# A change to a kernel

A Trainium2 kernel in raw Bass. Each change is traced through the code before it is run; then its result is given, and at the end why.

## The inputs

From the reference program:

~~~python
kernel_name = 'mk_seq_postln_d1_jaxref_r4_af8b33'
~~~

The reference program's inputs, by name, type and shape:

~~~text
L0_attn_x: float32 [8, 1024, 256]
L0_attn_Wq1: float32 [256, 256]
L0_attn_Wq2: float32 [256, 256]
L0_attn_Wk1: float32 [256, 256]
L0_attn_Wk2: float32 [256, 256]
L0_attn_Wv: float32 [512, 256]
L0_attn_Wc: float32 [256, 512]
L0_attn_gn_w: float32 [32]
L0_attn_gn_b: float32 [32]
L0_attn_gamma: float32 [32]
L0_attn_lq1: float32 [16, 1, 1]
L0_attn_lk1: float32 [16, 1, 1]
L0_attn_lq2: float32 [16, 1, 1]
L0_attn_lk2: float32 [16, 1, 1]
L0_ffn_wqkv: float32 [2, 256, 1536]
L0_ffn_q_scale: float32 [2, 64]
L0_ffn_k_scale: float32 [2, 64]
L0_ffn_wo: float32 [2, 512, 256]
L0_ffn_ln_g: float32 [2, 256]
L0_ffn_ln_b: float32 [2, 256]
L0_ffn_w1: float32 [2, 256, 1364]
L0_ffn_b1: float32 [2, 1364]
L0_ffn_w2: float32 [2, 682, 256]
L0_ffn_b2: float32 [2, 256]
~~~

## The kernel

This version passes the check below. Parts that the changes do not touch are left out, as marked.

~~~python
import math
from contextlib import ExitStack
import concourse.bass as bass
from concourse import mybir
F32 = mybir.dt.float32
F32R = mybir.dt.float32r
BF16 = mybir.dt.bfloat16
ALU = mybir.AluOpType
ACT = mybir.ActivationFunctionType
AX_X = mybir.AxisListType.X
P = 128
EPS = 1e-5
# ... lines 13 to 16 left out
VC = 2 * HS
# ... lines 18 to 24 left out
LAYERS = 2
LHEADS = 8
LD = 64
WIN = 8
HID = 682
HB = 6
HLAST = HID - (HB - 1) * P
HPAIR = 64 + HLAST
NORM_SHIFT = 10
def done(n):
    return n + START
def sent(n):
    return 16 * n + START
# ... lines 38 to 78 left out
def fbank(m, use):
    return 2 if (m + use) % 2 else 7
V_USE = (0, 5, 12, 18)
def score_cols(hp, n):
    return slice(hp % 2 * 256, hp % 2 * 256 + n)
# ... lines 84 to 88 left out
def program(nc, d, nb):
    assert nb % 2 == 0
    with ExitStack() as ctx:
        top = [nc.sbuf_base]
        places = {}
        def sb(name, shape, dt):
            n = 2 if dt == BF16 else 4
            for x in shape[1:]:
                n *= x
            at = (top[0] + 31) // 32 * 32
            top[0] = at + n
            places[name] = at
            return nc.alloc_sbuf_tensor_at(name, shape, dt, offset=at)
        def low_of(tile, name, shape):
            return nc.alloc_sbuf_tensor_at(name, shape, F32R, offset=places[tile])
        def over(tile, name, shape):
            return nc.alloc_sbuf_tensor_at(name, shape, F32, offset=places[tile])
        def sem(name):
            s = ctx.enter_context(nc.semaphore(name))
            counters.append(s)
            return s
        counters = []
        ps = ctx.enter_context(nc.psum_tensor("ps", [P, 8, 512], F32))
# ... lines 112 to 163 left out
        wql = low_of("wqkv0", "wql", [P, 2, 1536])
# ... lines 165 to 183 left out
        vt = sb("vt", [P, 2, 512], F32)
        ptw = sb("ptw", [P, 4, 4, P], F32)
        oth = sb("oth", [P, 4, 512], F32R)
        otl = sb("otl", [P, 4, 512], F32R)
        cn = sb("cn", [P, 2, 512], F32)
        sqf = sb("sqf", [P, 2, 512], F32)
        cnl = low_of("cn", "cnl", [P, 2, 512])
        cnh = low_of("sqf", "cnh", [P, 2, 512])
        both = sb("both", [P, 2, 512], F32)
        assert top[0] <= base_late, top[0]
        top[0] = base_late
        wo = sb("wo", [P, 4, 256], F32)
        wol = low_of("wo", "wol", [P, 4, 256])
        woh = sb("woh", [P, 4, 256], F32R)
        xh = sb("xh", [P, 2, 2, P], F32R)
        xl = sb("xl", [P, 2, 2, P], F32R)
        w1 = sb("w1", [P, 2, 2 * HB - 1, P], F32)
# ... lines 201 to 213 stand in the diff
        sqx = sb("sqx", [P, 2, 512], F32)
        wqkv = [wqkv0, over("xf", "wqkv1", [P, 2, 1536])]
        assert places["sqx"] + 4096 == places["xf"] + 12288
        rlx = sb("rlx", [P, 512], F32)
        assert top[0] <= nc.sbuf_top, top[0]
        const_ready = sem("const_ready")
        w_ready = sem("w_ready")
        x_ready = [sem(f"x_ready{i}") for i in range(4)]
        ident_ready = sem("ident_ready")
        lam_ready = sem("lam_ready")
        proj_full = sem("proj_full")
        high_done = sem("high_done")
        rest_done = sem("rest_done")
        mid_done = sem("mid_done")
        low_done = sem("low_done")
        v_done = sem("v_done")
        op_ready = [sem(f"op_ready{u}") for u in range(UNROLL)]
# ... lines 231 to 270 left out
        w2_ready = sem("w2_ready")
# ... lines 272 to 308 left out
        ssum_done = sem("ssum_done")
        fm_full = sem("fm_full")
        fc_done = sem("fc_done")
        fs_done = sem("fs_done")
        fv_full = sem("fv_full")
        fl_done = sem("fl_done")
        fr_done = sem("fr_done")
        fn_done = sem("fn_done")
        ch_done = sem("ch_done")
        cl_done = sem("cl_done")
        bw_full = sem("bw_full")
        b1_done = sem("b1_done")
        w1h_done = sem("w1h_done")
        w1l_done = sem("w1l_done")
        g_full = sem("g_full")
        gv_done = sem("gv_done")
        a_full = sem("a_full")
# ... lines 326 to 331 stand in the diff
        xf_sum = sem("xf_sum")
        xfc_sum = sem("xfc_sum")
        lm_full = sem("lm_full")
        lc_done = sem("lc_done")
        lq_done = sem("lq_done")
        lqc_sum = sem("lqc_sum")
        lvar_full = sem("lvar_full")
        ll_done = sem("ll_done")
        lr_done = sem("lr_done")
        last_done = sem("last_done")
        storedf = sem("storedf")
        TENSORS_A = 6
        ALL = nb * HEADS
        SLOTS_ALL = AHEAD + (ALL - 2) * SLOTS + 1
        ITER = nb * LAYERS
        LAST = ITER * WIN
        FIRST = 2 * nb * (LAYERS - 1)
# ... lines 349 to 351 left out
        def _(sp):
# ... lines 353 to 358 left out
            def load_x(b):
                for half in range(2):
                    if b >= 2:
                        sp.wait_ge(z_done, done((b - 2) * 4 + 2 * half + 2))
                    cols = slice(half * 512, half * 512 + 512)
                    sp.dma_start(xt[:, b % 2, :, cols], d["x"][b, :, :, cols].rearrange("c p t -> p c t")).then_inc(x_ready[b % 2 * 2 + half], 16)
            def store_x(b):
                for half in range(2):
                    cols = slice(half * 512, half * 512 + 512)
                    sp.wait_ge(norm_done, done(b * 2 + half + 1))
                    sp.dma_start(d["sx"][b, :, :, cols].rearrange("c p t -> p c t"), z[:, :, cols]).then_inc(stored[half], 16)
# ... lines 370 to 385 left out
            def values_out(g):
# ... lines 387 to 392 left out
                rows = slice(VC * (h % 4), VC * (h % 4 + 1))
                sp.dma_start(ya[rows, h // 4, :], wy[64:96, h % 2, :]).then_inc(y_ready[h % 2], 16)
                sp.dma_start(yb[rows, :], wy[96:128, h % 2, :]).then_inc(y_ready[h % 2], 16)
# ... lines 396 to 399 left out
            def load(lb, half):
# ... lines 401 to 403 left out
                if lb >= nb:
                    sp.wait_ge(storedb[half], sent(lb - nb + 1))
                sp.dma_start(xs[:, :, 1 + half * 512:513 + half * 512],
                             d["sx"][lb, :, :, half * 512:half * 512 + 512].rearrange("c p t -> p c t")).then_inc(xs_ready[half], 16)
            def load_second_phase():
                for u in range(UNROLL):
                    sp.wait_ge(op_ready[u], sent(12 * ALL // UNROLL))
                for half in range(2):
                    sp.wait_ge(stored[half], sent(1))
# ... lines 413 to 440 left out
            for half in range(2):
                sp.wait_ge(stored[half], sent(nb))
            def load_first(m):
                n = m - FIRST
                b, half = divmod(n, 2)
                if n:
                    sp.wait_ge(storedf, sent(n))
# ... lines 448 to 472 left out
            fill(b1, "b1", 0, b1_ready)
            fill(w2, "w2", 0, w2_ready)
# ... lines 475 to 479 left out
            for lb in range(ITER):
# ... lines 481 to 484 left out
                if lb == nb:
# ... lines 486 to 489 left out
                    sp.wait_ge(hh_done, done(lb * 2 * HB))
                    fill(w1, "w1", 1, w1_ready)
                    fill(b1, "b1", 1, b1_ready)
                if lb:
                    hand_over(2 * lb - 1)
                if lb == nb:
                    fill(w2, "w2", 1, w2_ready)
# ... lines 497 to 504 left out
            sp.wait_ge(storedf, sent(HALVES - FIRST))
        @block.tensor
        def _(pe):
            pe.wait_ge(w_ready, sent(TENSORS_A))
# ... lines 509 to 525 left out
            def project_qk(b, k, bank, kcs):
                c, n, half = k // 8, k % 8 // 2, k % 2
                if kcs[0] == 0:
                    pe.wait_ge(x_ready[b % 2 * 2 + half], sent(b // 2 + 1))
# ... lines 530 to 534 left out
            def project_v(b, n, bank, blocks):
                j, t = n // 2, n % 2
                if blocks[0] == 0:
                    pe.wait_ge(x_ready[b % 2 * 2 + t], sent(b // 2 + 1))
# ... lines 539 to 544 left out
            def project_out(b, n, bank, fs):
                oc, half = n % 2, n // 2
                for f in fs:
                    pe.wait_ge(yn_done, done(b * 4 + f + 1))
                    mmi = in_columns(bank, 0, 512, wc[:, f, oc * P:(oc + 1) * P],
# ... lines 550 to 588 left out
            def piece(g, k, slot):
                r, c0, w, _ = PIECES[k % 12]
                u, i = g % UNROLL, k // 12
                if k == 0:
                    pe.wait_ge(op_ready[u], sent((g - u) * 3 + 12))
# ... lines 594 to 602 left out
            def scores(g, kb, i):
                u = g % UNROLL
                if kb == 0:
                    if g:
                        extra_read(g - 1, i)
                    if i == 0:
                        pe.wait_ge(mrow_ready, sent(2 * g + 2))
# ... lines 610 to 706 left out
            def tail_out(n, f):
                b, oc, half = nb - 1, n % 2, n // 2
# ... lines 709 to 715 left out
                mmi = pe.matmul(ps[:, TAIL_BANK[n], :], wc[:, f, oc * P:(oc + 1) * P],
# ... lines 717 to 732 left out
            def project(W, n, bank, kc):
                cols = slice(n * 512, n * 512 + 512)
                if kc == 0 and W % (nb * WIN) == 0:
                    pe.wait_ge(wql_done, done(W // (nb * WIN) * 3 + n + 1))
                for i, (v, w) in enumerate(((xh, wqh), (xl, wqh), (xh, wql))):
                    mmi = pe.matmul(ps[:, bank, :], v[:, W % 2, kc, :], w[:, kc, cols],
# ... lines 739 to 753 left out
            def values(W, kc):
                m, c = half_of(W), W % 4
                if kc == 0:
# ... lines 757 to 771 left out
                    if m >= 0 and c == 3:
                        pe.wait_ge(hh_done, done(m * HB + 4))
                mmi = project(W, 2, fbank(m, V_USE[c]), kc)
# ... lines 775 to 793 left out
            def scores(W, hp):
# ... lines 795 to 803 left out
                for q in range(2):
                    rows = slice(64 * q, 64 * q + 64)
                    pe.matmul(ps[:, 4 + q, score_cols(hp, n)], qp[rows, hp, :],
                              kp[rows, hp, :, :].rearrange("p a k -> p (a k)")[:, 0:n], start=True, stop=True).then_inc(s_full, 1)
# ... lines 808 to 834 left out
            def attention_out(m, oc, fs, beside):
                if m < 0:
                    for f in fs:
                        tail_out(oc, f)
                    return
                if oc == 0 and fs[0] == 0:
# ... lines 841 to 844 left out
                if oc == 1 and fs[0] == 0:
# ... lines 846 to 849 left out
                cols = slice(oc * P, (oc + 1) * P)
                for f in fs:
                    for n, (w, v) in enumerate(((woh, oth), (woh, otl), (wol, oth))):
                        mmi = pe.matmul(ps[:, fbank(m, 1 + oc), :], w[:, f, cols], v[:, f, :],
# ... lines 854 to 856 left out
            def mean(m):
# ... lines 858 to 862 left out
                pe.matmul(ps[:, fbank(m, 3), :], mean_w[:], both[:, 0, :], start=True, stop=True).then_inc(fm_full, 1)
            def variance(m):
# ... lines 865 to 869 left out
                pe.matmul(ps[:, fbank(m, 4), :], mean_w[:], both[:, 1, :], start=True, stop=True).then_inc(fv_full, 1)
# ... lines 871 to 885 left out
            def weigh_bias(l):
                pe.wait_ge(lnp_ready, sent(l + 1))
                pe.wait_ge(w1_ready, sent(l + 1))
# ... lines 889 to 893 left out
            def inner(m, out, j, cols, kc, wait):
                if wait:
                    pe.wait_ge(ch_done, done(2 * m + kc + 1))
                pe.matmul(out, w1h[:, kc, j, cols], cnh[:, kc, :], start=kc == 0, stop=False)
                pe.matmul(out, w1l[:, kc, j, cols], cnh[:, kc, :], start=False, stop=False)
                if wait:
                    pe.wait_ge(cl_done, done(2 * m + kc + 1))
                return pe.matmul(out, w1h[:, kc, j, cols], cnl[:, kc, :], start=False, stop=kc == 1)
            def gate(m, j, beside, kcs=(0, 1)):
# ... lines 903 to 920 left out
                for kc in kcs:
                    if j < HB - 1:
                        mmi = inner(m, ps[:, fbank(m, 6 + j), :], j, slice(0, P), kc, j == 0)
                    else:
                        mmi = inner(m, ps[0:HPAIR, fbank(m, 6 + j), :], 2 * HB - 2, slice(0, HPAIR), kc, False)
                if kcs[-1] == 1:
                    mmi.then_inc(g_full, 1)
            def hidden(m, j, beside, kcs=(0, 1)):
                if m < 0:
                    if j == 0:
                        for kc in kcs:
                            tail_variance(1, kc)
                    return
                if kcs[0] == 1:
                    pass
                elif j == 0:
                    pe.wait_ge(gv_done, done(m * HB + 6))
                elif j == 1:
                    if beside:
                        pe.wait_ge(vt_done, done(4 * m + 7))
                else:
                    pe.wait_ge(hh_done, done(m * HB + j - 1))
                for kc in kcs:
                    mmi = inner(m, ps[:, fbank(m, 13 + j), :], HB - 1 + j, slice(0, P), kc, False)
                if kcs[-1] == 1:
                    mmi.then_inc(a_full, 1)
            def ffn_out(m, oc, js, beside):
# ... lines 948 to 961 stand in the diff
                m, c = half_of(W), W % 4
                if c == 0:
                    queries(W + 1, 0)
                    queries(W + 1, 1)
                    scores(W, 2)
                    scores(W, 3)
                    transpose_p(W, 0)
                    keys(W + 1, 0)
                    keys(W + 1, 1)
                    values(W, 0)
                    values(W, 1)
                    if W % (nb * WIN) == 4:
                        weigh_bias(W // (nb * WIN))
                    attention_out(m, 0, (0,), True)
                    transpose_p(W, 1)
                    attention_out(m, 0, (1,), True)
                    attention_out(m, 0, (2,), True)
# ... lines 979 to 1105 left out
            for oc in range(2):
                attention_out(m, oc, range(4), False)
# ... lines 1108 to 1115 left out
            for oc in range(2):
                ffn_out(m, oc, range(HB), False)
# ... lines 1118 to 1120 left out
        def _(act):
            act.wait_ge(w_ready, sent(TENSORS_A))
# ... lines 1123 to 1126 left out
            def high(b, k, bank):
                c, n, half = k // 8, k % 8 // 2, k % 2
                if b and k % 8 == 0:
                    for u in range(UNROLL):
                        last = (b - 1) * HEADS + 8 * c + 4 + u
                        act.wait_ge(op_ready[u], sent((last - u) * 3 + 12))
                act.wait_ge(proj_full, done(b * QKV_SLOTS + (k if k < 8 else k + 8) + 1))
                act.activation(part[:, 0, n, c, half * 512:half * 512 + 512], ps[:, bank, :], ACT.Copy).then_inc(high_done, 1)
            def middle(b, k):
                c, n, half = k // 8, k % 8 // 2, k % 2
                act.wait_ge(rest_done, done(b * 16 + k + 1))
                act.activation(part[:, 1, n, c, half * 512:half * 512 + 512], rest[:, k % 2, :], ACT.Copy).then_inc(mid_done, 1)
            def keep_v(b, n, bank):
# ... lines 1140 to 1143 left out
                act.activation(va[:, group % VGROUPS, 4 * t:4 * t + 4, :],
                               ps[:, bank, :].rearrange("p (k e) -> p k e", e=P), ACT.Copy).then_inc(v_done, 1)
# ... lines 1146 to 1167 left out
            def copy_out(g, half):
# ... lines 1169 to 1171 left out
                act.activation(ev[:, half * 512:half * 512 + 512], ps[:, 4 + half, :], ACT.Copy).then_inc(ev_done, 1)
# ... lines 1173 to 1213 left out
            def split_wqkv(l, n):
                if n == 0:
                    act.wait_ge(wq_ready[l], sent(1))
                if l and n == 0:
                    act.wait_ge(qk_full, done(nb * WIN))
                if l and n == 2:
                    act.wait_ge(v_full, done(nb * WIN))
                cols = slice(n * 512, n * 512 + 512)
                act.activation(wqh[:, :, cols], wqkv[l][:, :, cols], ACT.Copy).then_inc(wqh_done, 1)
            for g in range(ALL):
# ... lines 1224 to 1228 left out
                if g == ALL - 1:
                    split_wqkv(0, 0)
# ... lines 1231 to 1236 left out
                if g == ALL - 1:
                    split_wqkv(0, 1)
# ... lines 1239 to 1241 left out
                if g == ALL - 1:
                    split_wqkv(0, 2)
# ... lines 1244 to 1265 left out
            def values(W):
                act.wait_ge(v_full, done(W + 1))
                act.wait_ge(o_full, done(W * 4))
                act.activation(vt[:, W % 2, :], ps[:, fbank(half_of(W), V_USE[W % 4]), :], ACT.Copy).then_inc(vt_done, 1)
            def place_q(W):
# ... lines 1271 to 1273 left out
                act.activation(qp[:, :, :], ps[:, 3, :].rearrange("p (a k) -> p a k", a=4), ACT.Copy).then_inc(t_read, 1)
            def place_k(W):
# ... lines 1276 to 1278 left out
                act.activation(kp[:, :, W % 2, :], ps[:, 3, :].rearrange("p (a k) -> p a k", a=4), ACT.Copy).then_inc(t_read, 1)
# ... lines 1280 to 1286 left out
            def place_p(W, hp):
# ... lines 1288 to 1290 left out
                act.activation(ptw[:, hp, :, :].rearrange("p (q a) k -> p q a k", q=2)[:, :, 0:n, :],
                               ps[:, 3, :].rearrange("p (q a k) -> p q a k", q=2, a=2)[:, :, 0:n, :],
                               ACT.Copy).then_inc(t_read, 1)
            def split_wo(l):
                act.wait_ge(wo_ready, sent(l + 1))
                act.activation(woh[:, :, :], wo[:, :, :], ACT.Copy).then_inc(woh_done, 1)
            def heads_high(W):
# ... lines 1298 to 1301 left out
                act.activation(oth[:, :, c * P:(c + 1) * P], ps[:, 6, :].rearrange("p (a q) -> p a q", a=4),
                               ACT.Copy).then_inc(oh_done, 1)
# ... lines 1304 to 1311 left out
            def inverse_deviation(m):
# ... lines 1313 to 1318 left out
                act.activation(rlf[:, :], ps[:, fbank(m, 4), :], ACT.Ln, bias=eps_c[:, 0:1]).then_inc(fl_done, 1)
                act.wait_ge(fl_done, done(m + 1))
                act.activation(rlf[:, :], rlf[:, :], ACT.Exp, scale=-0.5).then_inc(fr_done, 1)
            def inputs_high(m):
                if m < 0:
                    return
                for kc in range(2):
                    act.wait_ge(fn_done, done(2 * m + kc + 1))
                    act.activation(cnh[:, kc, :], cn[:, kc, :], ACT.Copy).then_inc(ch_done, 1)
            def split_w1(l):
                act.wait_ge(lnp_ready, sent(l + 1))
                act.wait_ge(w1_ready, sent(l + 1))
                for kc in range(2):
                    act.activation(w1h[:, kc, :, :], w1[:, kc, :, :], ACT.Copy, scale=lnp[:, 0, kc:kc + 1]).then_inc(w1h_done, 1)
            def final_squares(m):
                n = m - FIRST
                if n < 0:
                    return
                act.wait_ge(lc_done, done(n + 1))
                act.wait_ge(lqc_sum, done(n))
                act.activation(sqx[:, :, :], xf[:, :, :], ACT.Square).then_inc(lq_done, 1)
            def final_inverse(m):
                n = m - FIRST
                if n < 0:
                    return
                act.wait_ge(lvar_full, done(n + 1))
                act.wait_ge(last_done, done(n))
                act.activation(rlx[:, :], ps[:, 6, :], ACT.Ln, bias=eps_c[:, 0:1]).then_inc(ll_done, 1)
                act.wait_ge(ll_done, done(n + 1))
                act.activation(rlx[:, :], rlx[:, :], ACT.Exp, scale=-0.5).then_inc(lr_done, 1)
            def gate_out(m, j):
                if m < 0:
# ... lines 1351 to 1357 stand in the diff
                                   bias=b1[:, j:j + 1]).then_inc(gv_done, 1)
                else:
                    act.activation(gb_[0:HPAIR, j, :], ps[0:HPAIR, fbank(m, 6 + j), :], ACT.Identity,
                                   bias=b1[0:HPAIR, 2 * HB - 2:2 * HB - 1]).then_inc(gv_done, 1)
            def gelu_table(m):
                if m >= 0:
                    act.preload_act_table_set("gelu_and_others")
            def gelu(m, j):
                if m < 0:
                    return
                act.wait_ge(gv_done, done(m * HB + j + 1))
                if j < HB - 1:
# ... lines 1370 to 1375 stand in the diff
            def attend(W):
                m, c = half_of(W), W % 4
                if c == 0:
                    exps(W, 0)
                    exps(W, 1)
                    place_p(W, 0)
                    exps(W, 2)
                    exps(W, 3)
                    squares(W + 1)
                    values(W)
                    place_p(W, 1)
                    inverse_norms(W + 1)
                    place_p(W, 2)
                    place_p(W, 3)
                    if W % (nb * WIN) == 4:
                        split_w1(W // (nb * WIN))
                    place_q(W + 1)
# ... lines 1393 to 1395 left out
                elif c == 1:
# ... lines 1397 to 1399 left out
                    place_p(W, 0)
                    squares(W + 1)
                    inputs_high(m)
                    inverse_norms(W + 1)
                    values(W)
                    place_p(W, 1)
                    exps(W, 2)
                    gate_out(m, 0)
                    gate_out(m, 1)
                    exps(W, 3)
                    place_p(W, 2)
                    gate_out(m, 2)
                    place_p(W, 3)
                    gate_out(m, 3)
                    place_q(W + 1)
                    place_k(W + 1)
                    heads_high(W)
# ... lines 1417 to 1422 stand in the diff
                    exps(W, 0)
                    exps(W, 1)
                    squares(W + 1)
                    final_inverse(m - 1)
                    place_p(W, 0)
                    values(W)
                    inverse_norms(W + 1)
                    gelu_table(m)
                    gelu(m, 0)
                    gelu(m, 1)
                    gelu(m, 2)
                    gelu(m, 3)
                    gelu(m, 4)
                    gelu(m, 5)
# ... lines 1437 to 1448 stand in the diff
                    if m < 0:
                        log_variance(nb - 1, 1, TAIL_VAR[1])
                        inverse_deviation_z(nb - 1, 1)
# ... lines 1452 to 1457 stand in the diff
                    inverse_norms(W + 1)
                    values(W)
                    place_p(W, 1)
                    exps(W, 3)
                    place_p(W, 2)
                    place_p(W, 3)
                    place_q(W + 1)
                    place_k(W + 1)
                    heads_high(W)
                    if W % (nb * WIN) == 3:
                        split_wo(W // (nb * WIN))
                    if W == nb * WIN - 1:
                        split_wqkv(1, 2)
            squares(0)
            inverse_norms(0)
            over_time(nb * 4 - 1)
            place_q(0)
            place_k(0)
            for W in range(LAST):
                attend(W)
            m = half_of(LAST)
            final_squares(m - 1)
            squared_deviations(m)
            final_inverse(m - 1)
            inverse_deviation(m)
            inputs_high(m)
            for j in range(HB):
                gate_out(m, j)
            gelu_table(m)
# ... lines 1487 to 1492 stand in the diff
        def _(dve):
            dve.memset(mc[:, :, :, :], NEG).then_inc(const_ready, 1)
            dve.memset(kt[96:128, :, :, :], -1.0).then_inc(const_ready, 1)
            dve.wait_ge(w_ready, sent(TENSORS_A))
            dve.tensor_copy(ident_b[:], identf[:]).then_inc(ident_ready, 1)
            dve.tensor_tensor(lam_t[:, :, :], lam_in[:, 0:2, :], lam_in[:, 2:4, :], ALU.mult).then_inc(lam_ready, 1)
            dve.wait_ge(lam_ready, done(2))
            dve.tensor_scalar(lam_t[:, :, :], lam_t[:, :, :], 1.0, None, ALU.add).then_inc(lam_ready, 1)
            dve.wait_ge(lam_ready, done(3))
            dve.reciprocal(lam_t[:, :, :], lam_t[:, :, :]).then_inc(lam_ready, 1)
            dve.wait_ge(lam_ready, done(4))
            dve.tensor_tensor(lam_t[:, 0, :], lam_t[:, 1, :], lam_t[:, 0, :], ALU.subtract).then_inc(lam_ready, 1)
            dve.wait_ge(lam_ready, done(5))
            dve.tensor_scalar(nlam[:, :, :], lam_t[:, 0, :].unsqueeze(2).broadcast_to([P, HEADS, VC]),
                              -LAMBDA_INIT, None, ALU.add).then_inc(lam_ready, 1)
            dve.tensor_tensor(gsc[:, :], gnp[:, 0:2], gnp[:, 2:3].broadcast_to([P, 2]), ALU.mult).then_inc(lam_ready, 1)
            dve.wait_ge(lam_ready, done(7))
            dve.tensor_scalar(gsc[:, :], gsc[:, :], 1.0 - LAMBDA_INIT, None, ALU.mult).then_inc(lam_ready, 1)
            dve.wait_ge(lam_ready, done(8))
            dve.wait_ge(const_ready, done(8))
            def residual(b, k, bank):
# ... lines 1514 to 1519 left out
                dve.tensor_tensor(rest[:, k % 2, :], ps[:, bank, :], part[:, 0, n, c, half * 512:half * 512 + 512],
                                  ALU.subtract).then_inc(rest_done, 1)
            def add_x(b, n, bank):
                oc, cols = n % 2, slice(n // 2 * 512, n // 2 * 512 + 512)
                dve.wait_ge(out_full, done(b * 4 + n + 1))
                if b:
                    dve.wait_ge(stored[n // 2], sent(b))
                dve.tensor_tensor(z[:, oc, cols], ps[:, bank, :], xt[:, b % 2, oc, cols], ALU.add).then_inc(z_done, 1)
            def centre_z(b, half, bank):
                zh = z[:, :, half * 512:half * 512 + 512]
                dve.wait_ge(mean_full, done(b * 2 + half + 1))
                dve.tensor_tensor(zh, zh, ps[:, bank, :].unsqueeze(1).broadcast_to([P, 2, 512]),
                                  ALU.subtract).then_inc(cen_done, 1)
            def divide_z(b, half):
                zh = z[:, :, half * 512:half * 512 + 512]
                dve.wait_ge(rs_done, done(b * 2 + half + 1))
                dve.tensor_tensor(zh, zh, rla[:, half, :].unsqueeze(1).broadcast_to([P, 2, 512]), ALU.mult).then_inc(norm_done, 1)
# ... lines 1537 to 1552 left out
            def two_parts(g, slot):
# ... lines 1554 to 1558 left out
                dve.tensor_tensor(nm[:, 1, :, :], mm[:, :, :], nm[:, 0, :, :], ALU.subtract).then_inc(nm_done, 1)
            def copy_maxima(g, slot):
                dve.wait_ge(max_full, done(slot + 1))
                if g:
                    dve.wait_ge(mrow_ready, sent(2 * g))
                dve.tensor_copy(mt[:, :], psb[0:32, bank_of(slot), 0:P]).then_inc(max_free, 1)
            def normalise_head(g):
                dve.wait_ge(rb_done, done(g + 1))
                if g >= 2:
                    dve.wait_ge(y_ready[g % 2], sent(g - g % 2))
                dve.tensor_tensor(wy[64:128, g % 2, :], ev[0:64, :], rb, ALU.mult).then_inc(wy_done, 1)
            def sum_group(J):
                for p in range(2):
                    dve.wait_ge(y_ready[p], sent(4 * J + 4))
# ... lines 1573 to 1579 left out
            def over_time(J):
                j = J % 4
                of = slice(j, j + 1)
                dve.wait_ge(gr_done, done(J + 1))
                dve.tensor_scalar(ga[:, of], gl[:, of], gsc[:, 0:1], None, ALU.mult).then_inc(ga_done, 1)
                dve.wait_ge(ga_done, done(J + 1))
                dve.tensor_tensor(gb[:, of], mv[:, of, 0], ga[:, of], ALU.mult).then_inc(gt_done, 1)
                dve.wait_ge(gt_done, done(J + 1))
                dve.tensor_scalar(gb[:, of], gb[:, of], -1.0, gsc[:, 1:2], ALU.mult, ALU.add).then_inc(gb_done, 1)
                dve.wait_ge(gb_done, done(J + 1))
                dve.tensor_scalar(ya[:, j, :], ya[:, j, :], ga[:, of], gb[:, of], ALU.mult, ALU.add).then_inc(yn_done, 1)
# ... lines 1591 to 1646 left out
            def scale_table(l, lo, n):
                t = tab[:, lo:lo + n, :, :].rearrange("p w a e -> p w (a e)")
                s = scl[:, l, :, :].rearrange("p a e -> p (a e)")
                dve.tensor_tensor(t, t, s.unsqueeze(1).broadcast_to([P, n, 4 * LD]), ALU.mult).then_inc(tab_done, 1)
            dve.wait_ge(tab_ready, sent(2))
# ... lines 1652 to 1654 left out
            def norms(W):
# ... lines 1656 to 1661 left out
                dve.tensor_scalar(rn[:, :], rn[:, :], 1e-24, float(2 ** (2 * NORM_SHIFT)),
                                  ALU.max, ALU.mult).then_inc(ssc_done, 1)
            def rotate_own(W):
# ... lines 1665 to 1674 left out
                dve.tensor_tensor(ra[:, :, :, :], src, t[:, :, 0:1, :].broadcast_to([P, 2, LHEADS, LD]),
                                  ALU.mult).then_inc(ra_done, 1)
            def rotate_other(W):
# ... lines 1678 to 1683 left out
                for lo, frm in ((0, 32), (32, 0)):
                    dve.tensor_tensor(rr[:, :, :, lo:lo + 32], src[:, :, :, frm:frm + 32],
                                      t[:, :, 1:2, lo:lo + 32].broadcast_to([P, 2, LHEADS, 32]),
                                      ALU.mult).then_inc(ra_done, 1)
            def combine(W):
# ... lines 1689 to 1696 left out
                dve.tensor_tensor(r3, r3, nt[:, :].unsqueeze(2).broadcast_to([P, 2 * LHEADS, LD]),
                                  ALU.mult).then_inc(rot_done, 1)
# ... lines 1699 to 1707 left out
            def normalise(W, hp):
# ... lines 1709 to 1712 left out
                dve.tensor_tensor(sm[:, hp, :, 0:n], sm[:, hp, :, 0:n],
                                  sumw[:, hp, :].unsqueeze(2).broadcast_to([P, 2, n]), ALU.mult).then_inc(p_ready, 1)
            def heads_out(W):
                if W < 0:
                    return
                cols = slice(W % 4 * P, W % 4 * P + P)
                dve.wait_ge(oh_done, done(W + 1))
                dve.tensor_tensor(otl[:, :, cols], ps[:, 6, :].rearrange("p (a q) -> p a q", a=4), oth[:, :, cols],
                                  ALU.subtract).then_inc(o_read, 1)
            def residual(m, oc):
                if m < 0:
                    add_x(nb - 1, oc, TAIL_BANK[oc])
                    return
                if m == 0 and oc == 0:
                    dve.wait_ge(edge_ready, done(1))
                at = slice(1 + m % 2 * 512, 513 + m % 2 * 512)
                dve.wait_ge(wo_full, done(2 * m + oc + 1))
                dve.tensor_tensor(xm[:, oc, at], ps[:, fbank(m, 1 + oc), :], xs[:, oc, at], ALU.add).then_inc(xm_done, 1)
            def centre(m):
# ... lines 1732 to 1737 left out
                for kc in range(2):
                    dve.tensor_tensor(cn[:, kc, :], xm[:, kc, at - kc:at - kc + 512], ps[:, fbank(m, 3), :],
                                      ALU.subtract).then_inc(fc_done, 1)
            def divide(m):
# ... lines 1742 to 1745 left out
                for kc in range(2):
                    dve.tensor_tensor(cn[:, kc, :], cn[:, kc, :], rlf[:, :], ALU.mult).then_inc(fn_done, 1)
            def add_bias(l):
                dve.wait_ge(b1_ready, sent(l + 1))
                dve.wait_ge(bw_full, done(l + 1))
                dve.tensor_tensor(b1[:, :], ps[:, 6, 0:2 * HB - 1], b1[:, :], ALU.add).then_inc(b1_done, 1)
            def split_w1(l):
                for kc in range(2):
                    dve.wait_ge(w1h_done, done(2 * l + kc + 1))
                    dve.scalar_tensor_tensor(w1l[:, kc, :, :], w1[:, kc, :, :], lnp[:, 0, kc:kc + 1], w1h[:, kc, :, :],
                                             ALU.mult, ALU.subtract).then_inc(w1l_done, 1)
            def final_add(m):
# ... lines 1758 to 1760 left out
                dve.wait_ge(xo_done, done(2 * m + 2))
                dve.wait_ge(xf_ready, sent(n + 1))
                dve.tensor_tensor(xf[:, :, :], xo[:, :, :], xf[:, :, :], ALU.add).then_inc(xf_sum, 1)
            def final_centre(m):
                n = m - FIRST
                if n < 0:
                    return
                dve.wait_ge(lm_full, done(n + 1))
                dve.tensor_tensor(xf[:, :, :], xf[:, :, :], ps[:, 6, :].unsqueeze(1).broadcast_to([P, 2, 512]),
                                  ALU.subtract).then_inc(lc_done, 1)
            def final_normalise(m):
                n = m - FIRST
                if n < 0:
                    return
                dve.wait_ge(lr_done, done(n + 1))
                dve.tensor_tensor(xf[:, :, :], xf[:, :, :], rlx[:, :].unsqueeze(1).broadcast_to([P, 2, 512]),
                                  ALU.mult).then_inc(last_done, 1)
# ... lines 1778 to 1792 stand in the diff
                lb, half = divmod(m, 2)
                if oc == 0:
                    dve.wait_ge(b2_ready, sent(m // (2 * nb) + 1))
                    if m <= FIRST:
                        dve.wait_ge(storedb[1 - half], sent((m + 1) // 2))
                    else:
                        dve.wait_ge(xf_sum, done(m - FIRST))
                dve.wait_ge(w2_full, done(2 * m + oc + 1))
                dve.scalar_tensor_tensor(xo[:, oc, :], ps[:, fbank(m, 19 + oc), :], b2[:, oc:oc + 1],
                                         xm[:, oc, 1 + half * 512:513 + half * 512], ALU.add, ALU.add).then_inc(xo_done, 1)
            def attend(W):
                m, c = half_of(W), W % 4
                if c == 0:
                    largest(W, 0)
                    largest(W, 1)
                    heads_out(W - 1)
                    normalise(W, 0)
# ... lines 1810 to 1847 left out
                elif c == 2:
# ... lines 1849 to 1868 left out
                    if W == nb * WIN - 2 or W == nb * WIN + 2:
                        n = W // (nb * WIN)
                        dve.wait_ge(tab_ready, sent(3 + n))
# ... lines 1872 to 1919 left out
        def _(pool):
# ... lines 1921 to 1931 left out
            def low_parts(b, k):
                c, n, half = k // 8, k % 8 // 2, k % 2
                pool.wait_ge(mid_done, done(b * 16 + k + 1))
                pool.tensor_tensor(part[:, 2, n, c, half * 512:half * 512 + 512], rest[:, k % 2, :],
                                   part[:, 1, n, c, half * 512:half * 512 + 512], ALU.subtract).then_inc(low_done, 1)
            def place_values(g):
# ... lines 1938 to 1943 left out
                pool.tensor_tensor(vs[:, g % 2, :, :], v, nlam[:, h:h + 1, :].broadcast_to([P, 8, VC]),
                                   ALU.mult).then_inc(vs_ready, 1)
# ... lines 1946 to 1954 left out
            def window_step(kb):
                if kb == 1:
                    for u in range(UNROLL):
                        pool.wait_ge(op_ready[u], sent(12 * ALL // UNROLL))
# ... lines 1959 to 1974 left out
            def split_wqkv(l, n):
                cols = slice(n * 512, n * 512 + 512)
                pool.wait_ge(wqh_done, done(l * 3 + n + 1))
                pool.tensor_tensor(wql[:, :, cols], wqkv[l][:, :, cols], wqh[:, :, cols], ALU.subtract).then_inc(wql_done, 1)
            for g in range(ALL):
                for kb in range(8):
# ... lines 1981 to 1990 left out
                    if g == ALL - 1 and kb in (2, 4, 6):
                        split_wqkv(0, kb // 2 - 1)
            def combine(W):
                pool.wait_ge(rn_done, done(W + 1))
                pool.wait_ge(rot_done, done(W))
                pool.tensor_tensor(nt[:, :], rn2[:, :], rn2[:, :], ALU.mult).then_inc(nt_done, 1)
                pool.wait_ge(nt_done, done(W * 4 + 1))
                pool.tensor_tensor(nt[:, :], nt[:, :], rn[:, :], ALU.mult).then_inc(nt_done, 1)
                pool.wait_ge(nt_done, done(W * 4 + 2))
                pool.tensor_scalar(nt[:, :], nt[:, :], -0.5, 1.5, ALU.mult, ALU.add).then_inc(nt_done, 1)
                pool.wait_ge(nt_done, done(W * 4 + 3))
                pool.tensor_tensor(nt[:, :], nt[:, :], rn2[:, :], ALU.mult).then_inc(nt_done, 1)
            def sum_channels(m):
                at = 1 + m % 2 * 512
                pool.wait_ge(xm_done, done(2 * m + 2))
                pool.wait_ge(fm_full, done(m))
                pool.tensor_tensor(both[:, 0, :], xm[:, 0, at:at + 512], xm[:, 1, at - 1:at + 511], ALU.add).then_inc(xsum_done, 1)
            def sum_squares(m):
                pool.wait_ge(fs_done, done(m + 1))
                pool.wait_ge(fv_full, done(m))
                pool.tensor_tensor(both[:, 1, :], sqf[:, 0, :], sqf[:, 1, :], ALU.add).then_inc(ssum_done, 1)
            def inputs_low(m):
# ... lines 2013 to 2018 stand in the diff
                    return
                pool.wait_ge(xf_sum, done(n + 1))
                pool.wait_ge(lm_full, done(n))
                pool.tensor_tensor(bothf[:, 0, :], xf[:, 0, :], xf[:, 1, :], ALU.add).then_inc(xfc_sum, 1)
            def final_sum_squares(m):
                n = m - FIRST
                if n < 0:
                    return
                pool.wait_ge(lq_done, done(n + 1))
                pool.wait_ge(lvar_full, done(n))
                pool.tensor_tensor(bothf[:, 1, :], sqx[:, 0, :], sqx[:, 1, :], ALU.add).then_inc(lqc_sum, 1)
            def split_wo(l):
                pool.wait_ge(woh_done, done(l + 1))
                pool.tensor_tensor(wol[:, :, :], wo[:, :, :], woh[:, :, :], ALU.subtract).then_inc(wol_done, 1)
            def split_x(W):
                if W >= LAST:
                    return
                lb, w = divmod(W, WIN)
                if w % 4 == 0:
                    pool.wait_ge(xs_ready[w // 4], sent(lb + 1))
                if W >= 2:
                    pool.wait_ge(v_full, done(W - 1))
                for kc in range(2):
                    at = w * P + 1 - kc
                    i = pool.tensor_copy(xh[:, W % 2, kc, :], xs[:, kc, at:at + P])
                i.then_inc(xh_done, 1)
                pool.wait_ge(xh_done, done(W + 1))
                for kc in range(2):
                    at = w * P + 1 - kc
                    i = pool.tensor_tensor(xl[:, W % 2, kc, :], xs[:, kc, at:at + P], xh[:, W % 2, kc, :], ALU.subtract)
                i.then_inc(xl_done, 1)
            pool.wait_ge(z_done, done((nb - 1) * 4))
            pool.wait_ge(k2_ready, done(3))
            split_x(0)
            split_x(1)
            combine(0)
            for W in range(LAST):
                m = half_of(W)
                if m >= 0 and W % 4 == 1:
                    inputs_low(m)
# ... lines 2059 to 2069 stand in the diff
                    pool.memset(xm[:, :, 0:1], 0.0).then_inc(edge_ready, 1)
                if W % (nb * WIN) == 3:
                    split_wo(W // (nb * WIN))
                if m >= 0 and W % 4 == 0:
                    final_channels(m - 1)
                    sum_channels(m)
# ... lines 2076 to 2087 stand in the diff
    f = np.float32
    n = WIN * P
    half = np.arange(0, LD, 2, dtype=f)
    inv = f(1.0) / f(10000.0) ** (half / f(LD))
    t = np.arange(n, dtype=f)
    ang = t[:, None] * inv[None, :]
    base = (half + f(0.4 * LD)) / f(1.4 * LD)
    decay = base[None, :].astype(f) ** ((t - n // 2) / f(64.0))[:, None]
    cos, sin = np.cos(ang), np.sin(ang)
    up = f(2.0 ** NORM_SHIFT)
    rows = [np.concatenate([cos, cos], 1) * np.concatenate([decay, decay], 1) * f(8.0) * up,
            np.concatenate([-sin, sin], 1) * np.concatenate([decay, decay], 1) * f(8.0) * up,
            np.concatenate([cos, cos], 1) / np.concatenate([decay, decay], 1) * up,
            np.concatenate([-sin, sin], 1) / np.concatenate([decay, decay], 1) * up]
    tab = np.stack(rows, 1).astype(f)
    return tab.reshape(WIN, P, 4, LD).transpose(1, 0, 2, 3)
def layouts(inp):
    import numpy as np
    f = {k.removeprefix("L0_"): np.asarray(v) for k, v in inp.items()}
    out = {}
    nb = f["attn_x"].shape[0]
# ... lines 2109 to 2125 left out
    tiles[..., 2 * HB - 2, 0:HLAST] = w1[:, :, :, 0, last:]
    tiles[..., 2 * HB - 2, 64:HPAIR] = w1[:, :, :, 1, last:]
    out["w1"] = flat(tiles.transpose(0, 2, 1, 3, 4))
    w2 = np.pad(f["ffn_w2"], [(0, 0), (0, HB * P - HID), (0, 0)])
    out["w2"] = flat(w2.reshape(LAYERS, HB, P, 256).transpose(0, 2, 1, 3))
    b1 = f["ffn_b1"].reshape(LAYERS, 2, HID)
    bias = np.zeros((LAYERS, 2 * HB - 1, P), np.float32)
    bias[:, 0:HB - 1] = b1[:, 1, :last].reshape(LAYERS, HB - 1, P)
    bias[:, HB - 1:2 * HB - 2] = b1[:, 0, :last].reshape(LAYERS, HB - 1, P)
    bias[:, 2 * HB - 2, 0:HLAST] = b1[:, 0, last:]
    bias[:, 2 * HB - 2, 64:HPAIR] = b1[:, 1, last:]
    out["b1"] = flat(bias.transpose(0, 2, 1))
# ... lines 2138 to 2145 left out
_INS = ["x", "wqk", "wv", "wc", "gnp", "lam", "identf", "wqkv", "wo", "w1", "w2", "b1", "b2", "lnp", "scl", "tabc"]
# ... lines 2147 to 2153 left out
    nb = laid["x"].shape[0]
# ... lines 2155 to 2164 left out
~~~

## The check

Each version is built for the chip and then run in the instruction-level simulator with its race detector on. The run must end, and the outputs must be finite and agree with the reference within bounds. A version can fail by a data race, a semaphore race, a deadlock, NaN or inf, wrong values, a read of memory that it has not written, or a refusal by the build. The simulator fills memory that was never written with NaN and refuses most reads of bytes that still belong to an earlier tile.

## Change 1, to the kernel above

~~~diff
--- before.py
+++ after.py
@@ -201,13 +201,16 @@
         w1l = low_of("w1", "w1l", [P, 2, 2 * HB - 1, P])
         w1h = sb("w1h", [P, 2, 2 * HB - 1, P], F32R)
         w2 = sb("w2", [P, HB, 256], F32)
+        w2l = low_of("w2", "w2l", [P, HB, 256])
+        w2h = sb("w2h", [P, HB, 256], F32R)
         lnp = sb("lnp", [P, 2, 2], F32)
         b1 = sb("b1", [P, 2 * HB - 1], F32)
         b2 = sb("b2", [P, 2], F32)
         xm = sb("xm", [P, 2, 1025], F32)
         gb_ = sb("gates", [P, HB, 512], F32)
         glast = sb("glast", [HLAST, 512], F32)
-        hh = sb("hh", [P, HB, 512], F32)
+        hhl = low_of("gates", "hhl", [P, HB, 512])
+        hhh = sb("hhh", [P, HB, 512], F32R)
         xo = sb("xo", [P, 2, 512], F32)
         xf = sb("xf", [P, 2, 512], F32)
         bothf = sb("bothf", [P, 2, 512], F32)
@@ -326,6 +329,10 @@
         ge_done = sem("ge_done")
         hh_done = sem("hh_done")
         w2_full = sem("w2_full")
+        hhh_done = sem("hhh_done")
+        hhl_done = sem("hhl_done")
+        w2h_done = sem("w2h_done")
+        w2l_done = sem("w2l_done")
         xo_done = sem("xo_done")
         storedb = [sem(f"storedb{h}") for h in range(2)]
         xf_ready = sem("xf_ready")
@@ -948,14 +955,17 @@
                 if m < 0:
                     return
                 if oc == 0 and js[0] == 0:
-                    pe.wait_ge(w2_ready, sent(m // (2 * nb) + 1))
-                    pe.wait_ge(hh_done, done(m * HB + 6))
+                    pe.wait_ge(w2l_done, done(m // (2 * nb) + 1))
                 if oc == 1 and js[0] == 0 and beside:
                     pe.wait_ge(vt_done, done(4 * m + 8))
                 for j in js:
                     rows = slice(0, P if j < HB - 1 else HLAST)
-                    mmi = pe.matmul(ps[:, fbank(m, 19 + oc), :], w2[rows, j, oc * P:(oc + 1) * P], hh[rows, j, :],
-                                    start=j == 0, stop=j == HB - 1)
+                    out, cols = ps[:, fbank(m, 19 + oc), :], slice(oc * P, (oc + 1) * P)
+                    if oc == 0:
+                        pe.wait_ge(hhl_done, done(m * HB + j + 1))
+                    pe.matmul(out, w2h[rows, j, cols], hhh[rows, j, :], start=j == 0, stop=False)
+                    pe.matmul(out, w2l[rows, j, cols], hhh[rows, j, :], start=False, stop=False)
+                    mmi = pe.matmul(out, w2h[rows, j, cols], hhl[rows, j, :], start=False, stop=j == HB - 1)
                 if js[-1] == HB - 1:
                     mmi.then_inc(w2_full, 1)
             def attend(W):
@@ -1351,7 +1361,7 @@
                     return
                 if j == 0:
                     act.wait_ge(b1_done, done(m // (2 * nb) + 1))
-                    act.wait_ge(hh_done, done(m * HB))
+                    act.wait_ge(w2_full, done(2 * m))
                 act.wait_ge(g_full, done(m * HB + j + 1))
                 if j < HB - 1:
                     act.activation(gb_[:, j, :], ps[:, fbank(m, 6 + j), :], ACT.Identity,
@@ -1370,6 +1380,15 @@
                     act.activation(gb_[:, j, :], gb_[:, j, :], ACT.Gelu).then_inc(ge_done, 1)
                 else:
                     act.activation(glast[:, :], gb_[64:HPAIR, j, :], ACT.Gelu).then_inc(ge_done, 1)
+            def inner_high(m, j):
+                if m < 0:
+                    return
+                rows = slice(0, P if j < HB - 1 else HLAST)
+                act.wait_ge(hh_done, done(m * HB + j + 1))
+                act.activation(hhh[rows, j, :], gb_[rows, j, :], ACT.Copy).then_inc(hhh_done, 1)
+            def split_w2(l):
+                act.wait_ge(w2_ready, sent(l + 1))
+                act.activation(w2h[:, :, :], w2[:, :, :], ACT.Copy).then_inc(w2h_done, 1)
             def exp_table(m):
                 if m >= 0:
                     act.preload_act_table_set("natural_log_exp_and_others")
@@ -1417,6 +1436,8 @@
                     gate_out(m, 4)
                     gate_out(m, 5)
                     final_squares(m - 1)
+                    if W % (nb * WIN) == 5:
+                        split_w2(W // (nb * WIN))
                     if m < 0:
                         squares_z(nb - 1, 1)
                 elif c == 2:
@@ -1437,12 +1458,17 @@
                     exp_table(m)
                     exps(W, 2)
                     exps(W, 3)
+                    inner_high(m, 0)
                     place_p(W, 1)
+                    inner_high(m, 1)
+                    inner_high(m, 2)
                     place_p(W, 2)
                     place_p(W, 3)
                     place_q(W + 1)
                     place_k(W + 1)
                     heads_high(W)
+                    inner_high(m, 3)
+                    inner_high(m, 4)
                     if W == nb * WIN - 2:
                         split_wqkv(1, 0)
                         split_wqkv(1, 1)
@@ -1452,6 +1478,7 @@
                 else:
                     exps(W, 0)
                     exps(W, 1)
+                    inner_high(m, 5)
                     exps(W, 2)
                     place_p(W, 0)
                     squares(W + 1)
@@ -1487,6 +1514,8 @@
             for j in range(HB):
                 gelu(m, j)
             exp_table(m)
+            for j in range(HB):
+                inner_high(m, j)
             final_squares(m)
             final_inverse(m)
         @block.vector
@@ -1778,15 +1807,13 @@
             def gated(m, j):
                 if m < 0:
                     return
-                if j == 0:
-                    dve.wait_ge(w2_full, done(2 * m))
                 dve.wait_ge(ge_done, done(m * HB + j + 1))
                 if j < HB - 1:
                     dve.wait_ge(a_full, done(m * (HB - 1) + j + 1))
-                    dve.scalar_tensor_tensor(hh[:, j, :], ps[:, fbank(m, 13 + j), :], b1[:, HB - 1 + j:HB + j], gb_[:, j, :],
+                    dve.scalar_tensor_tensor(gb_[:, j, :], ps[:, fbank(m, 13 + j), :], b1[:, HB - 1 + j:HB + j], gb_[:, j, :],
                                              ALU.add, ALU.mult).then_inc(hh_done, 1)
                 else:
-                    dve.tensor_tensor(hh[0:HLAST, j, :], gb_[0:HLAST, j, :], glast[:, :], ALU.mult).then_inc(hh_done, 1)
+                    dve.tensor_tensor(gb_[0:HLAST, j, :], gb_[0:HLAST, j, :], glast[:, :], ALU.mult).then_inc(hh_done, 1)
             def output(m, oc):
                 if m < 0:
                     return
@@ -2013,6 +2040,15 @@
                 for kc in range(2):
                     pool.wait_ge(ch_done, done(2 * m + kc + 1))
                     pool.tensor_tensor(cnl[:, kc, :], cn[:, kc, :], cnh[:, kc, :], ALU.subtract).then_inc(cl_done, 1)
+            def inner_low(m, j):
+                if m < 0:
+                    return
+                rows = slice(0, P if j < HB - 1 else HLAST)
+                pool.wait_ge(hhh_done, done(m * HB + j + 1))
+                pool.tensor_tensor(hhl[rows, j, :], gb_[rows, j, :], hhh[rows, j, :], ALU.subtract).then_inc(hhl_done, 1)
+            def split_w2(l):
+                pool.wait_ge(w2h_done, done(l + 1))
+                pool.tensor_tensor(w2l[:, :, :], w2[:, :, :], w2h[:, :, :], ALU.subtract).then_inc(w2l_done, 1)
             def final_channels(m):
                 n = m - FIRST
                 if n < 0:
@@ -2059,11 +2095,6 @@
                 if W + 1 < LAST:
                     combine(W + 1)
                 split_x(W + 2)
-                if W == nb * WIN - 2:
-                    split_wqkv(1, 0)
-                    split_wqkv(1, 1)
-                if W == nb * WIN - 1:
-                    split_wqkv(1, 2)
                 if W == 3:
                     for half in range(2):
                         pool.wait_ge(stored[half], sent(nb))
@@ -2076,12 +2107,26 @@
                     sum_squares(m)
                 if m >= 0 and W % 4 == 1:
                     final_sum_squares(m - 1)
+                if W % (nb * WIN) == 5:
+                    split_w2(W // (nb * WIN))
+                if W % 4 == 2:
+                    for j in range(5):
+                        inner_low(m, j)
+                if W % 4 == 3:
+                    inner_low(m, 5)
+                if W == nb * WIN - 2:
+                    split_wqkv(1, 0)
+                    split_wqkv(1, 1)
+                if W == nb * WIN - 1:
+                    split_wqkv(1, 2)
             m = half_of(LAST)
             final_channels(m - 1)
             sum_channels(m)
             final_sum_squares(m - 1)
             sum_squares(m)
             inputs_low(m)
+            for j in range(HB):
+                inner_low(m, j)
             final_channels(m)
             final_sum_squares(m)
 def rotary_tables(np):
~~~

### Trace

**Step 1. The diff, hunk by hunk.**
- Allocation: `w2l` aliases `w2`, `w2h` is new (6 × 256 × 4 = 6144 bytes), `hhl` aliases `gates`, and `hhh` takes the place of `hh` at the same size.
- Semaphores: `hhh_done`, `hhl_done`, `w2h_done`, `w2l_done`.
- PE `ffn_out`: the waits on `w2_ready` and `hh_done` m*6+6 go. `w2l_done` and a per-j `hhl_done` come in, with three matmuls per j into `fbank(m, 19 + oc)`.
- ACT `gate_out`: waits on `w2_full` 2m in place of `hh_done` m*6.
- ACT: `inner_high`, `split_w2`, and their calls in c = 1, 2, 3 and the tail.
- DVE `gated`: loses its `w2_full` wait and writes `gb_` instead of `hh`.
- Pool: `inner_low`, `split_w2`, and `split_wqkv(1, …)` moved later in the loop body.

**Step 2. Space and aliases.** Growth is 6144 bytes and two of the new names are aliases. The total cannot be formed from the printed lines. The assertion `places["sqx"] + 4096 == places["xf"] + 12288` concerns xf, bothf and sqx, 4096 bytes each, so sqx is still at xf + 8192 and the equality holds.

**Step 3. Weights.** Does anyone read `w2l` or `w2h` before it is written? ACT waits `w2_ready` and writes all of `w2h`. Pool waits `w2h_done` l+1 and writes `w2l` over `w2`. PE waits `w2l_done` l+1, which also covers `w2h`. All three are SBUF operands, legal for Pool. For layer 1, W = 8nb+5; the refill `fill(w2, "w2", 1, w2_ready)` stands after `hand_over(2 * lb - 1)`, whose body is left out but whose place is unchanged. `w2h` is rewritten only after that fill, so it is behind the same point.

**Step 4. Gate buffer reuse.** Gate j of half m: `gate_out` writes `gb_`, `gelu` rewrites it, `gated` multiplies in place, ACT copies to `hhh`, Pool writes `hhl` over the same bytes, PE reads. Could the next half overwrite early? `gate_out(m, 0)` waits `w2_full` 2m, that is, both oc of half m−1, hence every matmul that read `hhh` or `hhl`. `inner_high(m, …)` follows on the same ACT queue, so `hhh` is guarded too. The wait removed from `gated` protected `hh`; its replacement bytes are protected by this one. For j = 5, rows 0:42 (HLAST = 682 − 640) are written, copied, subtracted and read; `glast` comes from rows 64:106. The ranges agree.

**Step 5. Semaphore counts.** Per half `hhh_done` and `hhl_done` get 6 each. Pool does j = 0..4 at W % 4 == 2 and j = 5 at W % 4 == 3; ACT does 0, 1, 2, 3, 4 in c = 2 and 5 in c = 3. PE awaits m*6+j+1. For m = 0 the values are 1..6, the tail gives m*6+1..m*6+6. No count is missing.

**Step 6. Deadlock.** Pool at W first issues `combine(W + 1)` and `split_x(W + 2)`, then waits `hhh_done` for j = 4, which ACT reaches after `place_q(W + 1)`. The rotation behind `place_q` needs `combine(W + 1)`, already issued. `split_wqkv(1, 0)` on Pool comes after the inner_low calls, and on ACT after `inner_high(m, 4)`, so the order matches. DVE's c = 2 body is largely left out; nothing printed closes a cycle.

**Step 7. What the removed `hh_done` m*6+6 protected.** It guarded the `hh` data, but did it also guard the PSUM bank? `fbank` gives 2 or 7 by the parity of m + use. `hidden` uses 13 + j for j = 0..4: 13, 14, 15, 16, 17. `ffn_out` oc 0 uses 19, oc 1 uses 20. Uses 17 and 19 have equal parity, so for m even both are bank 2, for m odd both bank 7. `ffn_out(m, 0)` therefore overwrites the bank that holds hidden j = 4, whose reader is DVE's `gated(m, 4)`: `ps[:, fbank(m, 13 + j), :]`. That read's completion is `hh_done` m*6+5. The old wait for m*6+6 covered it.

The new wait before the first matmul is `hhl_done` m*6+1. Its chain is Pool `inner_low(m, 0)`, ACT `inner_high(m, 0)`, `hh_done` m*6+1, that is `gated(m, 0)`. Nothing in it says that `gated(m, 4)` has run.

**Step 8. Does another wait order it in the loop?** In c = 3, PE `values` waits `hh_done` m*6+4, which covers only j = 3 (use 16, shared with use 18). PE waits on ACT's later c = 3 work could carry `inner_high(m, 5)`, issued after `hh_done` m*6+6. Where `ffn_out` stands in PE's c = 3 is left out, so the loop stays open.

**Step 9. The tail.** Here no neighbouring window supplies cover. PE's tail has `ffn_out(m, oc, range(HB), False)` after the hidden matmuls; the lines just before are left out. `hidden(m, 4)` waits only `hh_done` m*6+3. ACT issues `gelu` 0..5, then `inner_high` 0..5, and `inner_high(m, 0)` needs `hh_done` m*6+1. Pool then does `inner_low(m, 0)`. With m odd in the tail (the last half), hidden 4 fills bank 7 at use 17 (even sum gives 7), and use 19 is bank 7 as well. Once `hhl_done` reaches m*6+1, PE may issue the `start=True` matmul into bank 7 while `gated(m, 4)` has yet to read, or is reading, that bank. For example, a late hidden 4 on PE followed directly by `ffn_out` j = 0 has no wait on DVE in between.

PE's own order puts the second write after the first, but not after the DVE read. The Trainium skill's PSUM page says that a TensorE write and a VectorE access to one bank and quadrant must be kept apart by semaphore; the hardware does not arbitrate.

**Step 10. Could the data wait for j = 4 save it?** `hhl_done` m*6+5 does come, at the loop's j = 4, but the j = 0 to 3 matmuls have by then written the whole 512 columns of the bank. It is too late.

**Step 11. Weighing.** The weight split, the in-place gates and the counts hold. The lost bank guard is a write-after-read in PSUM that no printed semaphore orders, present at least in the tail on every run. Wrong values would need the overlap to occur in time; the race detector needs only the missing order. The forecast is a data race between PE's `ffn_out` oc 0 and DVE's `gated(m, 4)`.

Verdict before the run: it fails with a data race (chance of passing: 10 in 100).

### Result

The version deadlocked.

~~~text
DeadlockException: Deadlock detected!
simulate(): machine quiescent with 15 timeline(s) still parked — deadlock:
  Core 0: PE waits for PL, PL waits for ACT, ACT waits for PE.
  Core 0: PE is stuck at I-53907 (Matmult, kernel.py:966): hhl_done (Sem221) is 159 and must be >= 160. PL I-99088 (TensorTensor, kernel.py:2048) would add 1, but comes 1 instruction after I-99086, where PL is stuck; 96 more instructions would add to it.
  Core 0: PL is stuck at I-99086 (TensorTensor, kernel.py:2068): woh_done (Sem195) is 65 and must be >= 66. ACT I-72996 (Activation, kernel.py:1306) would add 1, but comes 7 instructions after I-72984, where ACT is stuck.
  Core 0: ACT is stuck at I-72984 (EventSemaphore, just before kernel.py:130
~~~

## Trying a fix

The counts fit START = 64 and nb = 8: PE lacks the `hhl_done` increment for m = 15, j = 5; Pool awaits `woh_done` for l = 1. Both belong to W = 67. Pool calls `split_wo(1)` before the new `inner_low(m, 5)`. ACT's `split_wo` ends c = 3, behind `place_p` and `heads_high`; ACT's line is cut, but its wait likely needs PE work behind `ffn_out`. At W = 3, `inner_low` returns because m < 0. `inner_low(m, 5)` must precede `split_wo` on Pool; moving ACT's split would disturb more. Separately, step 7 names the bank guard dropped with `hh_done`: a wait for m*6+5 must stand before `ffn_out`'s first matmul.

~~~diff
--- before.py
+++ after.py
@@ -957,4 +957,5 @@
                 if oc == 0 and js[0] == 0:
                     pe.wait_ge(w2l_done, done(m // (2 * nb) + 1))
+                    pe.wait_ge(hh_done, done(m * HB + 5))
                 if oc == 1 and js[0] == 0 and beside:
                     pe.wait_ge(vt_done, done(4 * m + 8))
@@ -2100,6 +2101,4 @@
                         pool.wait_ge(stored[half], sent(nb))
                     pool.memset(xm[:, :, 0:1], 0.0).then_inc(edge_ready, 1)
-                if W % (nb * WIN) == 3:
-                    split_wo(W // (nb * WIN))
                 if m >= 0 and W % 4 == 0:
                     final_channels(m - 1)
@@ -2115,4 +2114,6 @@
                 if W % 4 == 3:
                     inner_low(m, 5)
+                if W % (nb * WIN) == 3:
+                    split_wo(W // (nb * WIN))
                 if W == nb * WIN - 2:
                     split_wqkv(1, 0)
~~~

At W = 67 Pool serves `inner_low(m, 5)`, which needs only ACT's early `inner_high(m, 5)`, so PE can go on and ACT can reach `split_wo`. The `hh_done` wait orders `gated(m, 4)` before the matmul into its bank and asks for less than the original wait. Counts and space stay as they were. The second layer past W = 67 has not yet run; the refill of `w2` and the final normalisation there are the remaining risk, judged small. Chance of passing: 83 in 100.

The patched version passed the check.

The run confirms that both layers and the tail now end without deadlock or reported race; the patched version was not run on a chip. It cures the fault and keeps the split. At W = 67, Pool's `split_wo` now waits behind `inner_low(m, 5)`, and in every half the first matmul of `ffn_out` waits for `gated(m, 4)`. Placing that call directly before `split_wo` would serve too. The `hh_done` hunk was not tested alone. The message says that ACT waits for PE; which PE work it waits for rests on left-out lines, as "likely" admits.

## Why change 1 failed

Each queue stops at an unmet wait, and what stands behind it is not run, even when its own inputs are ready; the message shows the rule twice: the increment that PE needs stands behind Pool's `split_wo`, and the one that Pool needs stands behind ACT's unmet wait. ACT's own line is cut. The old kernel had the same `split_wo` calls, but `ffn_out` waited for DVE's `hh_done`, not for Pool. A chip would hang too (not run).

The bank guard has another rule: program order on PE does not order a matmul after DVE's read of the same bank. The old wait for m*6+6 did that.

The trace in hindsight. Step 6 went wrong. It walked Pool's order for c = 2, and wrote "nothing printed closes a cycle" without trying W % 4 == 3 at a layer boundary. It never asked what stands before `inner_low(m, 5)` on Pool's queue. The printed Pool loop puts `split_wo` first, and ACT's c = 3 list has `heads_high(W)` before `split_wo`. The `vt_done` 4m+8 wait places oc 1 of `ffn_out` no earlier than that same window, but the stuck matmul belongs to oc 0, whose place in c = 3 is left out. It is the message's "ACT waits for PE" that closes the cycle. Step 5's counts were right, but a count does not show an order.

The race of steps 7 to 10 is a separate finding. `done(m * HB + 5)` is exactly the count after `gated(m, 4)`, and the patched version adds that wait, so it no longer has it. The failing run reported no race, and the tail was never reached. "On every run" in step 11 therefore stays unshown, and ranking it first was wrong.

To carry over. When a consumer is made to wait for an engine that it did not wait for at that point before, list everything on that engine queued before the new work in each window, including steps that run only at layer boundaries, and follow each one's wait back to the consumer.
